# A change to a kernel

A Trainium2 kernel in raw Bass. Each change is traced through the code before it is run; then its result is given, and at the end why.

## The inputs

From the reference program:

~~~python
kernel_name = 'mk_lm_tower_d4_tok_ids1024_r4_bbac9d'
~~~

The reference program's inputs, by name, type and shape:

~~~text
x: int32 [8, 256]
L0_tok_weight: float32 [50257, 256]
L0_attn_ln1_g: float32 [256]
L0_attn_ln1_b: float32 [256]
L0_attn_ln2_g: float32 [256]
L0_attn_ln2_b: float32 [256]
L0_attn_Wr: float32 [256, 256]
L0_attn_Ww: float32 [256, 256]
L0_attn_Wk: float32 [256, 256]
L0_attn_Wv: float32 [256, 256]
L0_attn_Wo: float32 [256, 256]
L0_attn_time_decay: float32 [256]
L0_attn_time_first: float32 [256]
L0_attn_Wkey: float32 [1024, 256]
L0_attn_Wval: float32 [256, 1024]
L0_attn_Wrec: float32 [256, 256]
L0_ffn_gate_w: float32 [8, 256]
L0_ffn_w1: float32 [8, 256, 256]
L0_ffn_w2: float32 [8, 256, 256]
L0_ffn_w3: float32 [8, 256, 256]
L0_ffn_sw1: float32 [256, 256]
L0_ffn_sw2: float32 [256, 256]
L0_ffn_sw3: float32 [256, 256]
L0_ffn_expert_bias: float32 [8]
L1_attn_c_attn_w: float32 [768, 256]
L1_attn_c_attn_b: float32 [768]
L1_attn_q2l_w: float32 [32, 16]
L1_attn_q2l_b: float32 [32]
L1_attn_kv2l_w: float32 [32, 16]
L1_attn_kv2l_b: float32 [32]
L1_attn_l2o_w: float32 [16, 32]
L1_attn_l2o_b: float32 [16]
L1_attn_wqk_w: float32 [32, 32]
L1_attn_wqk_b: float32 [32]
L1_attn_cproj_w: float32 [256, 256]
L1_attn_cproj_b: float32 [256]
L1_ffn_router_w: float32 [256, 8]
L1_ffn_w_in: float32 [8, 256, 256]
L1_ffn_b_in: float32 [8, 256]
L1_ffn_w_out: float32 [8, 256, 256]
L1_ffn_b_out: float32 [8, 256]
L2_attn_Wq: float32 [256, 256]
L2_attn_bq: float32 [256]
L2_attn_Wk: float32 [256, 256]
L2_attn_bk: float32 [256]
L2_attn_Wv: float32 [256, 256]
L2_attn_bv: float32 [256]
L2_attn_Wo: float32 [256, 256]
L2_attn_bo: float32 [256]
L2_attn_idx_k: int32 [40]
L2_ffn_w_g: float32 [8, 256]
L2_ffn_c_fc: float32 [8, 256, 1024]
L2_ffn_c_proj: float32 [8, 1024, 256]
L3_attn_Wq: float32 [256, 256]
L3_attn_bq: float32 [256]
L3_attn_Wk: float32 [256, 256]
L3_attn_bk: float32 [256]
L3_attn_Wv: float32 [256, 256]
L3_attn_bv: float32 [256]
L3_attn_Wo: float32 [256, 256]
L3_attn_bo: float32 [256]
L3_attn_decay_params: float32 [16, 2]
L3_attn_mix_weights: float32 [16, 2]
L3_ffn_w_gate: float32 [1024, 256]
L3_ffn_w_up: float32 [1024, 256]
L3_ffn_w_down: float32 [256, 1024]
~~~

## The kernel

This version passes the check below. Parts that the changes do not touch are left out, as marked.

~~~python
from contextlib import ExitStack
import numpy as np
import concourse.bass as bass
from concourse import mybir
F32 = mybir.dt.float32
BF16 = mybir.dt.bfloat16
I32 = mybir.dt.int32
U32 = mybir.dt.uint32
ALU = mybir.AluOpType
ACT = mybir.ActivationFunctionType
AXX = mybir.AxisListType.X
ds = bass.ds
STAGES = 8
P = 128
D = 256
DC = D // P
B = 8
S = 256
ST = S // P
T = B * S
NT = T // P
# ... lines 22 to 69 left out
        last = pe.matmul(out, w[:, c, m0:m0 + m], xT[:, c, :], start=(c == 0), stop=(c == chunks - 1))
# ... lines 71 to 74 left out
        last = pe.matmul(out, xT[:, c, t * P:(t + 1) * P], w[:, c, :], start=(c == 0), stop=(c == chunks - 1))
# ... lines 76 to 103 left out
def embedding(nc, sh, x, table, load_next):
    BLK, QMAX, PART = 32, 31.0, 4
    NB = PART * D // BLK
    with ExitStack() as ctx, Signals(nc) as signals:
# ... lines 108 to 111 left out
        scale = sb("e_scale", [P, NB])
# ... lines 113 to 169 left out
def time_and_channel_mix(nc, sh, W, buf):
    FC = W["Wval"].shape[1]
    with ExitStack() as ctx, Signals(nc) as signals:
        sb = lambda name, shape, dt=F32: ctx.enter_context(nc.sbuf_tensor("a0_" + name, shape, dt))
        ps = lambda name, shape, dt=F32: ctx.enter_context(nc.psum_tensor("a0_" + name, shape, dt))
        sem = lambda name: signals("a0_" + name)
# ... lines 176 to 199 left out
        o_ready, key_ready, ksq_ready, rec_ready, trec_ready, val_ready = (
            sem(n) for n in ("o_ready", "key_ready", "ksq_ready", "rec_ready", "trec_ready", "val_ready"))
# ... lines 202 to 398 left out
K = 2
# ... lines 400 to 413 left out
def route(nc, sh, name, gate, kind, attn, bias=None):
    wt, attn_kind, attn_w = attn
    with ExitStack() as ctx, Signals(nc) as signals:
        sb = lambda n, shape, dt=F32: ctx.enter_context(nc.sbuf_tensor(f"{name}_{n}", shape, dt))
        ps = lambda n, shape, dt=F32: ctx.enter_context(nc.psum_tensor(f"{name}_{n}", shape, dt))
        sem = lambda n: signals(f"{name}_{n}")
        gw = sb("gw", [P, DC, E])
        bias_row = sb("bias", [P, E])
# ... lines 422 to 432 left out
        w2 = sb("w2", [P, K, NT])
# ... lines 434 to 444 left out
        w_in, var, rst, consts = sem("w_in"), sem("var"), sem("rst"), sem("consts")
# ... lines 446 to 449 left out
        with nc.Block() as block:
# ... lines 451 to 489 left out
            def _(a):
                a.drain().then_inc(xn_free, 2)
                with a.Fori(0, B // 2) as k:
                    for p in range(2):
                        a.wait_ge(turned_ready, k * 2 + p + 1)
                        a.copy(xT[p][:], turned[p][:]).then_inc(xT_ready, 1)
                        a.copy(sh.xn_all[:, ds(k * 2 * ST + p * ST, ST), :], xn[p][:]).then_inc(xn_free, 1)
# ... lines 497 to 499 left out
            def _(v):
# ... lines 501 to 521 left out
                v.wait_ge(w_in, 16 if bias is None else 32)
# ... lines 523 to 641 left out
def dispatch(g, sh, buf, sent, scaled=None, scaled_ready=None):
    for j in range(KT):
# ... lines 644 to 646 left out
        g.indirect_dma_start(out=buf, out_offset=bass.IndirectOffsetOnAxis(
            ap=sh.slot[:, j:j + 1].bitcast(U32), axis=0), in_=src, in_offset=None).then_inc(sent, 16)
# ... lines 649 to 651 left out
        if j % SCALED_GROUP == SCALED_GROUP - 1:
            v.drain().then_inc(scaled_ready, 1)
# ... lines 654 to 659 stand in the diff
        sem = lambda n: signals(f"{name}_{n}")
# ... lines 661 to 667 stand in the diff
        sg = sb("sg", [P, DC, TILE])
        hT = sb("hT", [P, DC, TILE])
# ... lines 670 to 672 left out
        p_u = [ps(f"p_u{p}", [P, DC, TILE]) for p in range(2)] if gated else None
        p_o = [ps(f"p_o{p}", [P, TB, D]) for p in range(2)]
# ... lines 675 to 696 stand in the diff
                    sp.dma_start(xin[p][:], sh.xn_all[:, ds(i * ST, ST), :]).then_inc(x_in[p], 16)
# ... lines 698 to 707 stand in the diff
                    for p in range(2):
                        load_sequence(p, p)
# ... lines 710 to 723 left out
            def _(pe):
                def turn_tile(i, k, p):
                    pe.wait_ge(x_in[p], k * 16 + 16)
# ... lines 727 to 733 stand in the diff
                    if gated:
                        for c in range(DC):
                            last = project(pe, p_u[p][:, c, :], w3[p], xT[p], c * P)
                        last.then_inc(u_ready, 1)
# ... lines 738 to 743 stand in the diff
                turn_tile(0, 0, 0)
                with pe.Fori(0, n_tiles // 2 - 1) as k:
# ... lines 746 to 750 left out
            def _(a):
                def copy_turned(i, p):
                    a.wait_ge(turned, i + 1)
                    a.copy(xT[p][:], p_t[p][:]).then_inc(xT_ready, 1)
                def store(i, p):
                    a.wait_ge(y_ready, i + 1)
                    a.dma_start(rows(obuf, i), y[p][:]).then_inc(stored[p], 16)
                def tile(i, p, first, ahead):
                    a.wait_ge(g_ready, i + 1)
                    if gated:
                        a.activation(sg[:], p_g[p][:], ACT.Silu).then_inc(sg_ready, 1)
# ... lines 762 to 768 stand in the diff
                    if not first:
                        store(i - 1, 1 - p)
                a.preload_act_table(ACT.Silu if gated else ACT.Gelu_apprx_tanh)
# ... lines 772 to 784 left out
            def _(v):
                def tile(i, k, p, reused):
                    if gated:
                        v.wait_ge(sg_ready, i + 1)
                        v.wait_ge(u_ready, i + 1)
                        v.tensor_tensor(hT[:], sg[:], p_u[p][:], ALU.mult).then_inc(h_ready, 1)
                    v.wait_ge(o_ready, i + 1)
                    if reused:
                        v.wait_ge(stored[p], k * 16)
                    if gated:
                        v.tensor_copy(y[p][:], p_o[p][:]).then_inc(y_ready, 1)
                    else:
                        v.tensor_tensor(y[p][:], p_o[p][:], bc(bo[p][:], [P, TB, D]), ALU.add).then_inc(y_ready, 1)
# ... lines 798 to 804 left out
H = 16
HD = D // H
# ... lines 807 to 876 left out
    wt.bq, wt.bk, wt.bo = sb("bq", [P, DC]), sb("bk", [P, DC]), sb("bo", [P, D])
    if kind == "latent":
        wt.bvf = sb("bvf", [P, DC])
        wt.bd_q, wt.bd_k, wt.bd_o = (sb(n, [P, 2, P]) for n in ("bd_q", "bd_k", "bd_o"))
        wt.bd_kv, wt.bd_qk = sb("bd_kv", [P, D]), sb("bd_qk", [P, P])
        wt.rot, wt.cos, wt.sin = sb("rot", [P, P]), sb("cos", [P, S]), sb("sin", [P, S])
        wt.bl_q, wt.bl_k, wt.bl_qk, wt.bl_o = (sb(n, [P, 1]) for n in ("bl_q", "bl_k", "bl_qk", "bl_o"))
        wt.bl_v = sb("bl_v", [P, LAT])
    else:
        wt.bv, wt.parity = sb("bv", [P, D]), sb("parity", [P, 2])
# ... lines 887 to 894 left out
def load_attention(sp, wt, kind, w, cleared, came):
    def load(dst, src, **how):
        sp.dma_start(dst, src, **how).then_inc(came, 16)
        loads.append(dst)
# ... lines 899 to 939 left out
def attention(nc, sh, name, kind, wt, results, shared=False, masks=None):
    latent, sparse, decayed = kind == "latent", kind == "sparse", kind == "decay"
    V = LAT if latent else HD
    CC = H * V // P
# ... lines 944 to 949 stand in the diff
        sem = lambda n: signals(f"{name}_{n}")
        stats, mv, rstd = sb("stats", [P, ST, 6]), sb("mv", [P, ST, 2]), sb("rstd", [P, ST, 1])
        xn = sb("xn", [P, ST, D])
        xT = sb("xT", [P, DC, S])
        Wq, Wk, Wv, Wo, bq, bk, bo = wt.Wq, wt.Wk, wt.Wv, wt.Wo, wt.bq, wt.bk, wt.bo
# ... lines 955 to 957 left out
        prT = [sb(f"prT{i}", [P, SW]) for i in range(2)]
# ... lines 959 to 964 left out
        A, Bk, Dk = (ps(n, [P, 2, 512]) for n in ("A", "B", "D"))
        C = ps("C", [P, 2, 512])
        halves = lambda bank: bank.rearrange("p (a s) -> p a s", a=2)
        chunks4 = lambda t: t[:].rearrange("p b (a s) -> p (b a) s", a=2)
        D0, D1, C1 = halves(Dk[:, 0, :]), halves(Dk[:, 1, :]), halves(C[:, 1, :])
        c_ps = chunks4(C)[:, 0:CC, :]
        z = {n: sem(n) for n in (
            "gathered0", "gathered1", "shared0", "shared1", "added", "var", "rst", "xn_ready", "turned", "xT_ready", "q_ps", "k_ps", "v_ps", "q_ready", "k_ready",
            "v_ready", "s_ps", "neg_ready", "exp_ready", "pT_ps", "pT_ready", "o_ps", "rden_ready", "rwide_ready", "r_ps",
            "ctx_read", "ctx_ready", "out_ps", "out_read", "consts")}
        if latent:
            qf, kf, vf = (sb(n, [P, DC, S]) for n in ("qf", "kf", "vf"))
            ql, kl, qr, t1, t2 = (sb(n, [P, 4, S]) for n in ("ql", "kl", "qr", "t1", "t2"))
            kr, qq = ([sb(f"{n}{p}", [P, 4, S]) for p in range(2)] for n in ("kr", "qq"))
            vl = [sb(f"vl{p}", [P, ST, H, LAT]) for p in range(2)]
            bvf, bd_q, bd_k, bd_kv, bd_o, bd_qk = wt.bvf, wt.bd_q, wt.bd_k, wt.bd_kv, wt.bd_o, wt.bd_qk
            rot, cos, sin = wt.rot, wt.cos, wt.sin
            bl_q, bl_k, bl_qk, bl_o, bl_v = wt.bl_q, wt.bl_k, wt.bl_qk, wt.bl_o, wt.bl_v
            mask = sb("mask", [P, SW])
            yT = sb("yT", [P, DC, S])
            z.update({n: sem(n) for n in (
                "ql_ps", "kl_ps", "vl_ps", "rq_ps", "rk_ps", "qk_ps", "vf_ready", "ql_ready",
                "kl_ready", "vl_ready", "qcos_ready", "kcos_ready", "qsin_ready", "ksin_ready", "qr_ready", "kr_ready",
                "qq_ready", "y_ps", "y_ready")})
            keys, qrows = kr, [qq, qq]
        else:
            qe, qo, kT = ([sb(f"{n}{p}", [P, DC, S]) for p in range(2)] for n in ("qe", "qo", "kT"))
# ... lines 992 to 998 stand in the diff
        if sparse:
# ... lines 1000 to 1007 left out
            headsel = sb("headsel", [H, D])
            smax, ssum = sb("smax", [P, ST, H]), sb("ssum", [P, ST, H])
            mwork, best8 = sb("mwork", [H, S]), sb("best8", [H, 8])
            mrow = [sb(f"mrow{p}", [H, S]) for p in range(2)]
# ... lines 1012 to 1015 left out
            z.update({n: sem(n) for n in (
# ... lines 1017 to 1030 left out
        with nc.Block() as block:
# ... lines 1032 to 1040 left out
            def _(g):
# ... lines 1042 to 1074 left out
                def widen(b):
                    g.wait_ge(z["rden_ready"], b + 1)
                    g.tensor_copy(rwide[:], rden[:].unsqueeze(3).broadcast_to([P, ST, H, V])).then_inc(z["rwide_ready"], 1)
                for b in range(B):
                    rstd_of(g, sh, mv, rstd, z["var"], z["rst"], b + 1)
                    if latent:
                        g.wait_ge(z["ql_ready"], b + 1)
                        g.tensor_tensor(t1[:], ql[:], bc(cos[:], [P, 4, S]), ALU.mult).then_inc(z["qcos_ready"], 1)
                        g.wait_ge(z["qcos_ready"], b + 1)
                        g.wait_ge(z["qsin_ready"], b + 1)
                        g.tensor_tensor(qr[:], t1[:], t2[:], ALU.add).then_inc(z["qr_ready"], 1)
                        g.wait_ge(z["kl_ready"], b + 1)
                        g.wait_ge(z["qr_ready"], b + 1)
                        g.tensor_tensor(t1[:], kl[:], bc(cos[:], [P, 4, S]), ALU.mult).then_inc(z["kcos_ready"], 1)
# ... lines 1089 to 1095 left out
            def _(pe):
                def scores(b, p, h):
                    c, r, odd = head_rows(h)
                    rows = slice(r, r + GROUP_ROWS)
                    for t in range(ST):
                        last = pe.matmul(A[:, h % 2, SCOL[t]:SCOL[t] + KEYS[t]], qrows[odd][p][rows, c, t * P:(t + 1) * P],
                                         keys[p][rows, c, 0:KEYS[t]], start=True, stop=True)
# ... lines 1103 to 1108 stand in the diff
                def turn_probs(b, h):
                    pe.wait_ge(z["exp_ready"], b * H + h + 1)
                    for t in range(ST):
                        for kb in range(KEYS[t] // P):
                            at = t * P if kb == 0 else S + (t * P if not latent else 0)
                            last = pe.transpose(Bk[:, h % 2, at:at + P], pr[h % 2][:, SCOL[t] + kb * P:SCOL[t] + (kb + 1) * P],
                                                sh.ident[:])
                    last.then_inc(z["pT_ps"], 1)
                def values(b, p, h):
                    pe.wait_ge(z["pT_ready"], b * H + h + 1)
                    c, r, odd = head_rows(h)
                    out = c_ps[r:r + GROUP_ROWS, c, :]
                    for kb in range(ST):
                        v_ = vl[p][:, kb, h, :] if latent else (ve, vo)[odd][p][:, kb, h // 2, :, :].rearrange("p a d -> p (a d)")
                        q0 = S - P if latent and kb else 0
                        last = pe.matmul(out[:, q0:S], v_, prT[h % 2][:, kb * S:kb * S + S - q0],
                                         start=(kb == 0 and (latent or not odd)),
                                         stop=(kb == ST - 1 and (latent or odd == 1)))
                    if h == H - 1:
                        last.then_inc(z["o_ps"], 1)
                def prepare(b, p, step):
                    if step == 4:
                        pe.wait_ge(z["xn_ready"], b + 1)
                        turn(pe, D0, xn, sh.ident[:]).then_inc(z["turned"], 1)
                        if sparse:
                            for c in range(DC):
                                for t in range(ST):
                                    last = pe.matmul(D1[:, c, 0:SAMPLES], xn[:, t, c * P:(c + 1) * P], pick[:, t, :],
                                                     start=(t == 0), stop=(t == ST - 1))
                            last.then_inc(z["xs_ps"], 1)
                    if step == 5:
                        pe.wait_ge(z["xT_ready"], b + 1)
# ... lines 1141 to 1161 stand in the diff
                                for j in range(4):
                                    blocks = stat in (bd_q, bd_k)
# ... lines 1164 to 1170 stand in the diff
                                    last = pe.matmul(Dk[:, t, c * D:(c + 1) * D], vf[:, c, t * P:(t + 1) * P], bd_kv[:],
                                                     start=True, stop=True)
                            last.then_inc(z["vl_ps"], 1)
                        return
                    if step == 7:
                        if sparse:
                            pe.wait_ge(z["xs_ready"], b + 1)
                        for t in range(ST):
                            last = project_rows(pe, D1[:, t, :], xT, Wv, t)
# ... lines 1180 to 1185 stand in the diff
                            for k in range(DC):
                                last = pe.matmul(C1[:, c, 64:65], Wv[:, k, c * P:(c + 1) * P], xsum[:, k:k + 1],
                                                 start=(k == 0), stop=(k == DC - 1))
                        last.then_inc(z["ks_ps"], 1)
                    if sparse and step in (10, 11):
                        t = step - 10
                        pe.wait_ge(z["kd_ready"], b + 1)
                        pe.wait_ge(z["v_ready"], b + 1)
                        if t:
                            pe.wait_ge(z["ss_read"], b * ST + 1)
                        else:
                            pe.wait_ge(z["k_ready"], b + 1)
# ... lines 1198 to 1202 left out
                    if sparse and step == 12:
                        pe.wait_ge(z["stand_ready"], b + 1)
                        for t in range(ST):
# ... lines 1206 to 1212 stand in the diff
                                last = pe.transpose(chunks4(Dk)[:, c, t * P:(t + 1) * P],
# ... lines 1214 to 1224 stand in the diff
                            for c in range(DC):
                                for j in range(2):
                                    last = pe.matmul(D0[:, c, :], bd_o[:, j, :], cT[:, 2 * c + j, :], start=(j == 0),
                                                     stop=(j == 1))
                            last.then_inc(z["y_ps"], 1)
                    if step == 3:
                        if latent:
                            pe.wait_ge(z["y_ready"], b + 1)
                        for t in range(ST):
                            last = project_rows(pe, (D1 if latent else C1)[:, t, :], yT if latent else cT, Wo, t)
                        last.then_inc(z["out_ps"], 1)
                def sequence(b, p, before, after):
                    for h in range(H):
# ... lines 1238 to 1254 stand in the diff
                            if h == 5 and before:
                                pe.wait_ge(z["out_read"], b)
                            prepare(b + 1, 1 - p, h)
                def first():
                    if sparse:
# ... lines 1260 to 1270 left out
            def _(a):
                def exps(b, p, h):
                    a.wait_ge(z["neg_ready"], b * H + h + 1)
                    for t in range(ST):
                        cols = slice(SCOL[t], SCOL[t] + KEYS[t])
                        src = sm[h % 2][:, cols] if latent or decayed else A[:, h % 2, cols]
                        a.activation(pr[h % 2][:, cols], src, ACT.Exp, bias=negmax[:, h, t:t + 1],
                                     accum_out=rsum[p][:, t, h:h + 1])
                    a.drain().then_inc(z["exp_ready"], 1)
                def copy_turned(b, h):
                    a.wait_ge(z["pT_ps"], b * H + h + 1)
                    a.copy(prT[h % 2][:], Bk[:, h % 2, 0:SW]).then_inc(z["pT_ready"], 1)
                def prepare(b, p, step):
                    if step == 4:
                        a.wait_ge(z["turned"], b + 1)
                        if sparse:
                            for c in range(DC):
                                a.activation(xT[:, c, :], D0[:, c, :], ACT.Identity, accum_out=xsum[:, c:c + 1])
                            a.drain().then_inc(z["xT_ready"], 1)
                            a.wait_ge(z["xs_ps"], b + 1)
                            a.copy(xsT[:], D1[:, :, 0:SAMPLES]).then_inc(z["xs_ready"], 1)
                        else:
# ... lines 1293 to 1318 stand in the diff
                                                    scale=float(HD) ** -0.5)
                        last.then_inc(z["q_ready"], 1)
                    if step == 6:
                        a.wait_ge(z["k_ps"], b + 1)
                        for c in range(DC):
                            last = a.activation(kT[p][:, c, :], D0[:, c, :], ACT.Identity, bias=bk[:, c:c + 1])
                        last.then_inc(z["k_ready"], 1)
                    if sparse and step == 8:
                        a.wait_ge(z["ks_ps"], b + 1)
                        for c in range(DC):
                            a.activation(ksT[:, c, :], C1[:, c, 0:SAMPLES], ACT.Identity, bias=bk[:, c:c + 1])
                            a.activation(meanT[p][:, 0, c:c + 1], C1[:, c, 64:65], ACT.Identity, bias=bvc[:, c:c + 1],
                                         scale=1.0 / S)
                        a.drain().then_inc(z["ks_ready"], 1)
                def tail(b, p, step):
                    if step == 0:
                        a.wait_ge(z["o_ps"], b + 1)
                        a.copy(ctx_raw[:], c_ps).then_inc(z["ctx_read"], 1)
                    if latent and step == 2:
                        a.wait_ge(z["y_ps"], b + 1)
                        a.activation(yT[:], D0, ACT.Identity, bias=bl_o[:, 0:1]).then_inc(z["y_ready"], 1)
                def sequence(b, p, before, after):
                    for h in range(H):
                        if h + 1 < H:
# ... lines 1343 to 1349 stand in the diff
                        if after:
                            prepare(b + 1, 1 - p, h)
                def first():
                    if not latent:
                        a.wait_ge(z["bqp_ready"], 1)
# ... lines 1355 to 1362 left out
            def _(v):
                def row_max(b, h):
                    v.wait_ge(z["s_ps"], b * H + h + 1)
# ... lines 1366 to 1373 left out
                    if latent:
                        for t in range(ST):
                            v.tensor_reduce(negmax[:, h, t:t + 1], src[:, SCOL[t]:SCOL[t] + KEYS[t]], AXX, ALU.max, negate=True)
                        v.drain().then_inc(z["neg_ready"], 1)
                    else:
                        v.tensor_reduce(negmax[:, h, :], src.rearrange("p (t k) -> p t k", t=ST), AXX, ALU.max,
                                        negate=True).then_inc(z["neg_ready"], 1)
                def copy_turned(b, h):
                    v.wait_ge(z["pT_ps"], b * H + h + 1)
                    v.tensor_copy(prT[h % 2][:], Bk[:, h % 2, 0:SW]).then_inc(z["pT_ready"], 1)
                def sum_samples(b, t):
                    v.wait_ge(z["ss_ps"], b * ST + t + 1)
                    for c in range(DC):
                        bank = (Dk[:, 0, :], C[:, 1, :])[c] if t == 0 else (Dk[:, 1, :], Dk[:, 0, :])[c]
                        src = bank[:, 0:8 * SAMPLES].rearrange("p (h u) -> p h u", u=SAMPLES)
# ... lines 1389 to 1407 left out
                def prepare(b, p, step):
# ... lines 1409 to 1419 left out
                    if step == 3:
                        v.wait_ge(z["rst"], b + 1)
                        for t in range(ST):
                            v.tensor_scalar(xn[:, t, :], sh.h[:, ds(b * ST + t, 1), :], mv[:, t, 0:1], rstd[:, t, 0:1],
                                            ALU.subtract, ALU.mult)
                        v.drain().then_inc(z["xn_ready"], 1)
# ... lines 1426 to 1447 stand in the diff
                            for t in range(ST):
                                v.tensor_tensor(dst[:, t, :, i, :], D1[:, t, :].rearrange("p (n a d) -> p n a d", a=2, d=HD)[:, :, i, :],
                                                bv[:].rearrange("p (n a d) -> p n a d", a=2, d=HD)[:, :, i, :], ALU.add)
                        v.drain().then_inc(z["v_ready"], 1)
                    if sparse:
# ... lines 1453 to 1474 left out
                        if step == 15:
                            v.tensor_scalar(mrow[p][:], mwork[:], NEG, None, ALU.is_equal)
                            v.drain().then_inc(z["rows_ready"], 1)
                def reciprocals(b, p):
                    v.wait_ge(z["exp_ready"], b * H + H)
                    v.reciprocal(rden[:], rsum[p][:]).then_inc(z["rden_ready"], 1)
                def tail(b, p, step):
                    if step == 1:
                        if sparse:
                            v.wait_ge(z["kept_ps"], b + 1)
# ... lines 1485 to 1487 left out
                        v.wait_ge(z["r_ps"], b + 1)
# ... lines 1489 to 1500 left out
                def sequence(b, p, before, after):
                    for h in range(H):
                        if h + 1 < H:
                            row_max(b, h + 1)
                        elif after:
# ... lines 1506 to 1512 stand in the diff
                        if after:
                            prepare(b + 1, 1 - p, h)
                def first():
                    if latent:
                        v.wait_ge(z["consts"], 1)
                    else:
# ... lines 1519 to 1524 left out
                        v.drain().then_inc(z["bqp_ready"], 1)
# ... lines 1526 to 1545 left out
def capacity_experts(nc, sh, buf, obuf, c_fc, c_proj, masks, decay_params, mix_weights):
# ... lines 1547 to 1552 left out
    with ExitStack() as ctx, Signals(nc) as signals:
        sb = lambda n, shape, dt=F32: ctx.enter_context(nc.sbuf_tensor("x2_" + n, shape, dt))
        ps = lambda n, shape, dt=F32: ctx.enter_context(nc.psum_tensor("x2_" + n, shape, dt))
        sem = lambda n: signals("x2_" + n)
# ... lines 1557 to 1566 left out
        x_in, wf_in, wp_in, stored = ([sem(f"{n}{p}") for p in range(2)] for n in ("x_in", "wf_in", "wp_in", "stored"))
        turned, xT_ready, g_ready, relu_ready, h_ready, o_ready, y_ready = (
            sem(n) for n in ("turned", "xT_ready", "g_ready", "relu_ready", "h_ready", "o_ready", "y_ready"))
        sent = sem("sent")
        decays = DecayMasks(nc, ctx, signals, masks, decay_params, mix_weights)
        rows = lambda m, e: m[ds(e * CAP, CAP), :].rearrange("(p t) d -> p t d", t=CB)
        with nc.Block() as block:
            @block.sync
            def _(sp):
                def load_x(e, p):
                    sp.dma_start(xin[p][:], rows(buf, e)).then_inc(x_in[p], 16)
                def load(e, p):
                    sp.dma_start(wf[p][:].rearrange("p c n -> p (c n)"), c_fc[ds(e, 1), :, :].rearrange("a p n -> (a p) n")
                                 ).then_inc(wf_in[p], 16)
                    sp.dma_start(wp[p][:].rearrange("p c n -> p (c n)"), c_proj[ds(e, 1), :, :].rearrange("a p n -> (a p) n")
                                 ).then_inc(wp_in[p], 16)
# ... lines 1583 to 1588 left out
                with sp.Fori(1, E // 2) as k:
                    for p in range(2):
                        sp.wait_ge(turned, k * 2 + (p - 1))
                        load_x(k * 2 + p, p)
                        sp.wait_ge(o_ready, k * (2 * CB) + (p - 1) * CB)
# ... lines 1594 to 1599 left out
            def _(pe):
# ... lines 1601 to 1607 left out
                def expert(e, k, p, ahead):
# ... lines 1609 to 1620 left out
                    pe.wait_ge(h_ready, e * GROUPS + GROUPS)
                    pe.wait_ge(wp_in[p], k * 16 + 16)
                    for t in range(CB):
                        if t >= 2:
                            pe.wait_ge(y_ready, e * CB + t - 1)
# ... lines 1626 to 1628 left out
                        last.then_inc(o_ready, 1)
# ... lines 1630 to 1636 left out
            def _(a):
                def copy_turned(e, p):
# ... lines 1639 to 1641 left out
                    a.copy(xT[p][:, :, 4 * P:CAP], p_t[DC][:, 0:DC, :]).then_inc(xT_ready, 1)
                def store(e, p):
                    a.wait_ge(y_ready, e * CB + CB)
                    a.dma_start(rows(obuf, e), y[p][:]).then_inc(stored[p], 16)
                def expert(e, p, first, ahead):
                    for n in range(GROUPS):
                        a.wait_ge(g_ready, e * GROUPS + n + 1)
                        if n >= GB:
                            a.wait_ge(h_ready, e * GROUPS + n - GB + 1)
# ... lines 1651 to 1668 left out
            def _(v):
                def expert(e, k, p, reused):
                    for n in range(GROUPS):
                        f, half = n // 2, n % 2
                        v.wait_ge(relu_ready, e * GROUPS + n + 1)
                        v.tensor_tensor(hT[:, f, half * HALF:(half + 1) * HALF], r[n % GB][:], r[n % GB][:], ALU.mult
                                        ).then_inc(h_ready, 1)
                    if reused:
                        v.wait_ge(stored[p], k * 16)
                    for t in range(CB):
                        v.wait_ge(o_ready, e * CB + t + 1)
                        v.tensor_copy(y[p][:, t, :], p_o[t % 2][:]).then_inc(y_ready, 1)
# ... lines 1681 to 1686 left out
def quantised_ffn(nc, sh, w_gate, w_up, w_down):
# ... lines 1688 to 1693 left out
    with ExitStack() as ctx, Signals(nc) as signals:
        sb = lambda n, shape, dt=F32: ctx.enter_context(nc.sbuf_tensor("q_" + n, shape, dt))
        ps = lambda n, shape, dt=F32: ctx.enter_context(nc.psum_tensor("q_" + n, shape, dt))
        sem = lambda n: signals("q_" + n)
# ... lines 1698 to 1715 left out
        w_in, asum_ready, wsum_ready, var, rst, halves_set = (
            sem(n) for n in ("w_in", "asum_ready", "wsum_ready", "var", "rst", "halves_set"))
        wq_ready, xq_ready, turned, xT_ready, g_ready, u_ready, sg_ready, bank_free, pq_ready, pT_ps, pT_ready, d_ready = (
# ... lines 1719 to 1729 left out
        with nc.Block() as block:
# ... lines 1731 to 1741 left out
            def _(pe):
# ... lines 1743 to 1763 left out
                def step(n, p, ahead):
# ... lines 1765 to 1770 left out
                    pe.wait_ge(pT_ready, n + 1)
# ... lines 1772 to 1777 left out
            def _(a):
# ... lines 1779 to 1784 left out
                def gated(n, p):
# ... lines 1786 to 1791 left out
                def step(n, p, ahead):
                    if ahead:
                        gated(n + 1, 1 - p)
                    a.wait_ge(pT_ps, n + 1)
                    a.copy(pqT[p][:], p_T[p][:]).then_inc(pT_ready, 1)
                blocks(a, lambda: gated(0, 0), step)
            @block.vector
            def _(v):
# ... lines 1800 to 1821 left out
                v.wait_ge(w_in, 48)
# ... lines 1823 to 1841 left out
                def levels(n, p):
                    for i in range(HALVES):
                        half = sg[p][:, i * HALF:(i + 1) * HALF]
                        v.wait_ge(sg_ready, n * HALVES + i + 1)
                        v.wait_ge(u_ready, n * HALVES + i + 1)
# ... lines 1847 to 1922 left out
def _chunked(*mats):
    parts = [m.reshape(m.shape[0], -1, 128, m.shape[2]).transpose(0, 2, 1, 3).reshape(m.shape[0], 128, -1)
             for m in mats]
    return np.ascontiguousarray(np.concatenate(parts, axis=2))
def kernel(**inputs):
# ... lines 1928 to 1936 left out
        arrays[name] = np.ascontiguousarray(turned(a[name]))
    arrays["L0_ffn_experts"] = _chunked(*(turned(np.concatenate([a[f"L0_ffn_w{m}"], a[f"L0_ffn_sw{m}"][None]]))
# ... lines 1939 to 1945 stand in the diff
    angle = (np.arange(S, dtype=np.float32)[None, :]
             * (1.0 / 10000.0 ** (2.0 * pair / LAT)).astype(np.float32)[:, None]).astype(np.float32)
# ... lines 1948 to 1961 left out
~~~

## The check

Each version is built for the chip and then run in the instruction-level simulator with its race detector on. The run must end, and the outputs must be finite and agree with the reference within bounds. A version can fail by a data race, a semaphore race, a deadlock, NaN or inf, wrong values, a read of memory that it has not written, or a refusal by the build. The simulator fills memory that was never written with NaN and refuses most reads of bytes that still belong to an earlier tile.

## Change 1, to the kernel above

~~~diff
--- before.py
+++ after.py
@@ -654,6 +654,7 @@
 def expert_tiles(nc, sh, name, buf, obuf, wts, n_tiles, gated, b_out=None):
     NM = 3 if gated else 2
     WCOLS = wts.shape[2]
+    W2 = WCOLS - DC * D
     with ExitStack() as ctx, Signals(nc) as signals:
         sb = lambda n, shape, dt=F32: ctx.enter_context(nc.sbuf_tensor(f"{name}_{n}", shape, dt))
         ps = lambda n, shape, dt=F32: ctx.enter_context(nc.psum_tensor(f"{name}_{n}", shape, dt))
@@ -661,7 +662,7 @@
         wbuf = [sb(f"w{p}", [P, WCOLS]) for p in range(2)]
         w1 = [w[:, 0:DC * D].rearrange("p (c n) -> p c n", c=DC) for w in wbuf]
         w3 = [w[:, DC * D:2 * DC * D].rearrange("p (c n) -> p c n", c=DC) for w in wbuf]
-        w2 = [w[:, (NM - 1) * DC * D:NM * DC * D].rearrange("p (c n) -> p c n", c=DC) for w in wbuf]
+        w2 = [w[:, W2:WCOLS].rearrange("p (c n) -> p c n", c=DC) for w in wbuf]
         bo = [sb(f"bo{p}", [P, D]) for p in range(2)] if not gated else None
         xin = [sb(f"xin{p}", [P, TB, D]) for p in range(2)]
         xT = [sb(f"xT{p}", [P, DC, TILE]) for p in range(2)]
@@ -675,22 +676,26 @@
         scaled = sb("scaled", [P, KT, D]) if gated else None
         scaled_ready, sent = sem("scaled_ready"), sem("sent")
         x_in = [sem(f"x_in{p}") for p in range(2)]
-        w_in = [sem(f"w_in{p}") for p in range(2)]
+        w_in, w2_in = ([sem(f"{n}{p}") for p in range(2)] for n in ("w_in", "w2_in"))
         stored = [sem(f"stored{p}") for p in range(2)]
         turned, xT_ready, g_ready, u_ready, sg_ready, h_ready, o_ready, y_ready, bank_free = (
             sem(n) for n in ("turned", "xT_ready", "g_ready", "u_ready", "sg_ready", "h_ready", "o_ready", "y_ready",
                              "bank_free"))
         rows = lambda m, i: m[ds(i * TILE, TILE), :].rearrange("(p t) d -> p t d", t=TB)
-        W_DMAS = 1 if gated else 2
+        W2_DMAS = 1 if gated else 2
         with nc.Block() as block:
             @block.sync
             def _(sp):
-                def load(i, p):
+                def load(i, p, before_w2=None):
                     e = sp.value_load(sh.tile_expert[0:1, ds(i, 1)], min_val=0, max_val=wts.shape[0] - 1)
-                    sp.dma_start(wbuf[p][:], wts[ds(e, 1), :, :].rearrange("a p n -> (a p) n")).then_inc(w_in[p], 16)
+                    matrices = wts[ds(e, 1), :, :].rearrange("a p n -> (a p) n")
+                    sp.dma_start(wbuf[p][:, 0:W2], matrices[:, 0:W2]).then_inc(w_in[p], 16)
+                    if before_w2:
+                        before_w2()
+                    sp.dma_start(wbuf[p][:, W2:WCOLS], matrices[:, W2:WCOLS]).then_inc(w2_in[p], 16)
                     if not gated:
                         sp.dma_start(bo[p][:], b_out[ds(e, 1), :].rearrange("a n -> (a n)").partition_broadcast(P)
-                                     ).then_inc(w_in[p], 16)
+                                     ).then_inc(w2_in[p], 16)
                 def load_x(i, p):
                     sp.dma_start(xin[p][:], rows(buf, i)).then_inc(x_in[p], 16)
                 def load_sequence(i, p):
@@ -698,10 +703,12 @@
                 def reload(k, p, rows_of):
                     sp.wait_ge(turned, k * 2 + (p - 1))
                     rows_of(k * 2 + p, p)
-                    sp.wait_ge(o_ready, k * 2 + (p - 1))
-                    if not gated:
-                        sp.wait_ge(y_ready, k * 2 + (p - 1))
-                    load(k * 2 + p, p)
+                    sp.wait_ge(u_ready if gated else h_ready, k * 2 + (p - 1))
+                    def used():
+                        sp.wait_ge(o_ready, k * 2 + (p - 1))
+                        if not gated:
+                            sp.wait_ge(y_ready, k * 2 + (p - 1))
+                    load(k * 2 + p, p, used)
                 for p in range(2):
                     load(p, p)
                 if gated:
@@ -727,7 +734,7 @@
                     turn(pe, p_t[p], xin[p], sh.ident[:]).then_inc(turned, 1)
                 def tile(i, k, p, ahead):
                     pe.wait_ge(xT_ready, i + 1)
-                    pe.wait_ge(w_in[p], k * (16 * W_DMAS) + 16 * W_DMAS)
+                    pe.wait_ge(w_in[p], k * 16 + 16)
                     for c in range(DC):
                         last = project(pe, p_g[p][:, c, :], w1[p], xT[p], c * P)
                     last.then_inc(g_ready, 1)
@@ -738,6 +745,7 @@
                     if ahead:
                         turn_tile(i + 1, k + p, 1 - p)
                     pe.wait_ge(h_ready, i + 1)
+                    pe.wait_ge(w2_in[p], k * (16 * W2_DMAS) + 16 * W2_DMAS)
                     for t in range(TB):
                         last = project_rows(pe, p_o[p][:, t, :], hT, w2[p], t)
                     last.then_inc(o_ready, 1)
@@ -762,7 +770,7 @@
                     else:
                         for c in range(DC):
                             last = a.activation(hT[:, c, :], p_g[p][:, c, :], ACT.Gelu_apprx_tanh,
-                                                bias=wbuf[p][:, 4 * D + c:4 * D + c + 1])
+                                                bias=wbuf[p][:, W2 - DC + c:W2 - DC + c + 1])
                         last.then_inc(h_ready, 1)
                     if ahead:
                         copy_turned(i + 1, 1 - p)
@@ -944,6 +952,7 @@
     KEYS = [P * (t + 1) if latent else S for t in range(ST)]
     SCOL = [sum(KEYS[:t]) for t in range(ST)]
     SW = sum(KEYS)
+    ACT_COPIES = [not sparse or h >= 7 for h in range(H)]
     with ExitStack() as ctx, Signals(nc) as signals:
         sb = lambda n, shape, dt=F32: ctx.enter_context(nc.sbuf_tensor(f"{name}_{n}", shape, dt))
         ps = lambda n, shape, dt=F32: ctx.enter_context(nc.psum_tensor(f"{name}_{n}", shape, dt))
@@ -992,7 +1001,7 @@
             ve, vo = ([sb(f"{n}{p}", [P, ST, H // 2, 2, HD]) for p in range(2)] for n in ("ve", "vo"))
             bv, parity = wt.bv, wt.parity
             bqp = sb("bqp", [P, 2, DC])
-            z.update({n: sem(n) for n in ("bqp_ready",)})
+            z.update({n: sem(n) for n in ("bqp_ready", "qo_ready")})
             keys, qrows = kT, [qe, qo]
         if latent or decayed:
             sm = [sb(f"sm{i}", [P, SW]) for i in range(2)]
@@ -1103,6 +1112,8 @@
                     last.then_inc(z["s_ps"], 1)
                 def first_scores(b, p):
                     pe.wait_ge(z["qq_ready" if latent else "q_ready"], b + 1)
+                    if not latent:
+                        pe.wait_ge(z["qo_ready"], b + 1)
                     pe.wait_ge(z["kr_ready" if latent else "k_ready"], b + 1)
                     pe.wait_ge(z["vl_ready" if latent else "v_ready"], b + 1)
                     scores(b, p, 0)
@@ -1141,21 +1152,21 @@
                         for c in range(DC):
                             last = project(pe, (D1 if latent else C1)[:, c, :], Wq, xT, c * P)
                         last.then_inc(z["q_ps"], 1)
-                    if step == 6:
+                    if step == (5 if latent else 6):
                         for c in range(DC):
                             last = project(pe, D0[:, c, :], Wk, xT, c * P)
                         last.then_inc(z["k_ps"], 1)
                     if latent:
                         whole = chunks4(Dk)
-                        if step == 7:
+                        if step == 6:
                             pe.wait_ge(z["q_ready"], b + 1)
                             for c in range(DC):
                                 last = project(pe, D1[:, c, :], Wv, xT, c * P)
                             last.then_inc(z["v_ps"], 1)
                         for at, src, stat, ready, done in (
-                                (8, qf, bd_q, ("k_ready", "vf_ready"), "ql_ps"), (9, kf, bd_k, ("ql_ready",), "kl_ps"),
-                                (11, ql, rot, ("vl_ready",), "rq_ps"), (12, kl, rot, ("qsin_ready",), "rk_ps"),
-                                (13, qr, bd_qk, ("qr_ready", "ksin_ready"), "qk_ps")):
+                                (7, qf, bd_q, ("k_ready", "vf_ready"), "ql_ps"), (8, kf, bd_k, ("ql_ready",), "kl_ps"),
+                                (10, ql, rot, ("vl_ready",), "rq_ps"), (11, kl, rot, ("qsin_ready",), "rk_ps"),
+                                (12, qr, bd_qk, ("qr_ready", "ksin_ready"), "qk_ps")):
                             if step == at:
                                 for n in ready:
                                     pe.wait_ge(z[n], b + 1)
@@ -1164,7 +1175,7 @@
                                     last = pe.matmul(whole[:, j, :], stat[:, j % 2, :] if blocks else stat[:],
                                                      src[:, j // 2 if blocks else j, :], start=True, stop=True)
                                 last.then_inc(z[done], 1)
-                        if step == 10:
+                        if step == 9:
                             pe.wait_ge(z["kl_ready"], b + 1)
                             for t in range(ST):
                                 for c in range(DC):
@@ -1180,6 +1191,7 @@
                         last.then_inc(z["v_ps"], 1)
                     if sparse and step == 8:
                         pe.wait_ge(z["q_ready"], b + 1)
+                        pe.wait_ge(z["qo_ready"], b + 1)
                         for c in range(DC):
                             project(pe, C1[:, c, 0:SAMPLES], Wk, xsT, c * P)
                         for c in range(DC):
@@ -1206,7 +1218,12 @@
                             last = pe.transpose(D1[0:H, 0, t * P:(t + 1) * P], smax[:, t, :], sh.ident[:])
                         last.then_inc(z["m_ps"], 1)
                 def tail(b, p, step):
-                    if step == 0:
+                    if sparse and step == 0:
+                        pe.wait_ge(z["rows_ready"], b + 1)
+                        for c in range(DC):
+                            last = pe.matmul(D1[:, c, :], headsel[:, c * P:(c + 1) * P], mrow[p][:], start=True, stop=True)
+                        last.then_inc(z["kept_ps"], 1)
+                    if step == 1:
                         pe.wait_ge(z["rwide_ready"], b + 1)
                         for t in range(ST):
                             for c in range(CC):
@@ -1214,11 +1231,6 @@
                                                     rwide[:, t, :, :].rearrange("p h v -> p (h v)")[:, c * P:(c + 1) * P],
                                                     sh.ident[:])
                         last.then_inc(z["r_ps"], 1)
-                        if sparse:
-                            pe.wait_ge(z["rows_ready"], b + 1)
-                            for c in range(DC):
-                                last = pe.matmul(D1[:, c, :], headsel[:, c * P:(c + 1) * P], mrow[p][:], start=True, stop=True)
-                            last.then_inc(z["kept_ps"], 1)
                     if step == 2:
                         pe.wait_ge(z["ctx_ready"], b + 1)
                         if latent:
@@ -1238,17 +1250,16 @@
                         turn_probs(b, h)
                         if h + 2 < H:
                             scores(b, p, h + 2)
-                        elif after:
-                            if h + 2 == H:
-                                first_scores(b + 1, 1 - p)
-                            else:
-                                scores(b + 1, 1 - p, 1)
                         if h >= 1:
                             if h == 1 and before:
                                 pe.wait_ge(z["ctx_read"], b)
                             values(b, p, h - 1)
                         elif before:
                             values(b - 1, 1 - p, H - 1)
+                        if after and h + 2 == H:
+                            first_scores(b + 1, 1 - p)
+                        elif after and h + 2 > H:
+                            scores(b + 1, 1 - p, 1)
                         if before:
                             tail(b - 1, 1 - p, h)
                         if after:
@@ -1293,26 +1304,25 @@
                             a.copy(xT[:], D0).then_inc(z["xT_ready"], 1)
                     if latent:
                         for at, dst, src, bias, came, done in (
-                                (5, qf, D1, bq, "q_ps", "q_ready"), (6, kf, D0, bk, "k_ps", "k_ready"),
-                                (7, vf, D1, bvf, "v_ps", "vf_ready")):
+                                (5, qf, D1, bq, "q_ps", "q_ready"), (5, kf, D0, bk, "k_ps", "k_ready"),
+                                (6, vf, D1, bvf, "v_ps", "vf_ready")):
                             if step == at:
                                 a.wait_ge(z[came], b + 1)
                                 for c in range(DC):
                                     last = a.activation(dst[:, c, :], src[:, c, :], ACT.Identity, bias=bias[:, c:c + 1])
                                 last.then_inc(z[done], 1)
                         for at, dst, bias, came, done in (
-                                (8, ql, bl_q, "ql_ps", "ql_ready"), (9, kl, bl_k, "kl_ps", "kl_ready"),
-                                (13, qq[p], bl_qk, "qk_ps", "qq_ready")):
+                                (7, ql, bl_q, "ql_ps", "ql_ready"), (8, kl, bl_k, "kl_ps", "kl_ready"),
+                                (12, qq[p], bl_qk, "qk_ps", "qq_ready")):
                             if step == at:
                                 a.wait_ge(z[came], b + 1)
                                 a.activation(dst[:], chunks4(Dk), ACT.Identity, bias=bias[:, 0:1]).then_inc(z[done], 1)
                         return
                     if step == 5:
                         a.wait_ge(z["q_ps"], b + 1)
-                        for i, q in enumerate((qe[p], qo[p])):
-                            for c in range(DC):
-                                last = a.activation(q[:, c, :], C1[:, c, :], ACT.Identity, bias=bqp[:, i, c:c + 1],
-                                                    scale=parity[:, i:i + 1])
+                        for c in range(DC):
+                            last = a.activation(qe[p][:, c, :], C1[:, c, :], ACT.Identity, bias=bqp[:, 0, c:c + 1],
+                                                scale=parity[:, 0:1])
                         if sparse:
                             for c in range(DC):
                                 last = a.activation(qs[:, c, :], C1[:, c, :], ACT.Identity, bias=bqs[:, c:c + 1],
@@ -1343,7 +1353,7 @@
                             exps(b, p, h + 1)
                         elif after:
                             exps(b + 1, 1 - p, 0)
-                        if latent or decayed:
+                        if ACT_COPIES[h]:
                             copy_turned(b, h)
                         if before:
                             tail(b - 1, 1 - p, h)
@@ -1426,22 +1436,28 @@
                         v.tensor_tensor(sh.h[:, ds(b * ST, ST), :], sh.h[:, ds(b * ST, ST), :], bc(bo[:], [P, ST, D]), ALU.add)
                         v.drain()
                     if latent:
-                        if step == 10:
+                        if step == 9:
                             v.wait_ge(z["vl_ps"], b + 1)
                             v.tensor_tensor(vl[p][:].rearrange("p t h l -> p (t h) l"),
                                             Dk[:].rearrange("p a (h l) -> p (a h) l", l=LAT),
                                             bc(bl_v[:], [P, ST * H, LAT]), ALU.add).then_inc(z["vl_ready"], 1)
-                        if step == 11:
+                        if step == 10:
                             v.wait_ge(z["rq_ps"], b + 1)
                             v.tensor_tensor(t2[:], chunks4(Dk), bc(sin[:], [P, 4, S]), ALU.mult).then_inc(z["qsin_ready"], 1)
-                        if step == 12:
+                        if step == 11:
                             v.wait_ge(z["rk_ps"], b + 1)
                             v.tensor_tensor(kr[p][:], chunks4(Dk), bc(sin[:], [P, 4, S]), ALU.mult).then_inc(z["ksin_ready"], 1)
                             v.drain()
-                        if step == 13:
+                        if step == 12:
                             v.wait_ge(z["kcos_ready"], b + 1)
                             v.tensor_tensor(kr[p][:], kr[p][:], t1[:], ALU.add).then_inc(z["kr_ready"], 1)
                         return
+                    if step == 5:
+                        v.wait_ge(z["q_ps"], b + 1)
+                        for c in range(DC):
+                            last = v.tensor_scalar(qo[p][:, c, :], C1[:, c, :], parity[:, 1:2], bqp[:, 1, c:c + 1],
+                                                   ALU.mult, ALU.add)
+                        last.then_inc(z["qo_ready"], 1)
                     if step == 7:
                         v.wait_ge(z["v_ps"], b + 1)
                         for i, dst in enumerate((ve[p], vo[p])):
@@ -1506,7 +1522,7 @@
                             row_max(b + 1, 0)
                         if h == H - 1:
                             reciprocals(b, p)
-                        if sparse:
+                        if not ACT_COPIES[h]:
                             copy_turned(b, h)
                         if before:
                             tail(b - 1, 1 - p, h)
@@ -1939,7 +1955,7 @@
                                           for m in (1, 3, 2)))
     b_in = a["L1_ffn_b_in"].reshape(E, DC, P).transpose(0, 2, 1)
     arrays["L1_ffn_experts"] = np.ascontiguousarray(np.concatenate(
-        [_chunked(a["L1_ffn_w_in"], a["L1_ffn_w_out"]), b_in], axis=2))
+        [_chunked(a["L1_ffn_w_in"]), b_in, _chunked(a["L1_ffn_w_out"])], axis=2))
     arrays["L2_ffn_c_fc"] = _chunked(a["L2_ffn_c_fc"])
     arrays["L2_ffn_c_proj"] = _chunked(a["L2_ffn_c_proj"])
     pair = np.arange(P) % LAT // 2
~~~

### Trace

1. The diff, hunk by hunk.
   - expert_tiles: adds `W2`; moves the `w2` view; splits the weight load over `w_in` and `w2_in`. `reload` now waits on u_ready/h_ready first and on o_ready later. PE waits on `w2_in` before the w2 matmuls. The bias columns move.
   - attention: `ACT_COPIES` lets ScalarE do the prT copies for sparse h >= 7. `qo` moves from ScalarE to VectorE under `qo_ready`, and PE waits on it in first_scores and sparse step 8.
   - Latent steps move one earlier, with the k projection at step 5. `kept_ps` stays at tail step 0, and `r_ps` moves to step 1. first_scores moves after values.
   - kernel: host array order becomes w_in, b_in, w_out.

2. Does the weight layout agree with its views? Gated: WCOLS = 3*512 = 1536 and W2 = 1024, so w2 is 1024:1536 and w3 512:1024. The host order `(1, 3, 2)` places w2 last. Ungated: WCOLS = 512+2+512 = 1026 and W2 = 514. The bias is at `W2 - DC + c` = 512, 513, and the host puts b_in between the matrices. The w3 slice is unused there. Layout closes.

3. Is w1 overwritten while still in use? Tile i = 2k+p reuses the slot of tile i-2, and the wait is for i-1 = 2k+p-1. For k=1, p=0 that is u_ready >= 1: tile 0's u matmuls follow its g matmuls on PE. Ungated, h_ready >= 1 comes after ScalarE has read the bias columns, and that activation had waited for g_ready. The second part waits for o_ready >= 1, plus y_ready for `bo`. Closes.

4. Are the counts of the weight semaphores right? w_in gains 16 per trip, and PE waits `k * 16 + 16`: 16, 32, and so on. Ungated w2_in gains 32 per trip and is waited at 32, 64, so only full sums pass. The Trainium skill warns about two DMAs in flight on one semaphore; here both must land for 32, and the next pair is issued only after o_ready, which follows PE's wait. VectorE reads `bo` after o_ready, which comes after that wait. Closes.

5. Latent steps. Step 5 writes D1 (q) and D0 (k) after xT_ready, so D0's transpose has been read; `out_read` is still waited at h == 5. Step 6 writes v into D1 after q_ready. Step 7 fills all of Dk after k_ready and vf_ready. Steps 8 to 12 keep their waits, and the readers in ScalarE and VectorE moved by the same one step. ScalarE step 5 runs q then k, as PE does. qq_ready comes at step 12, before first_scores at h=14. Closes.

6. Tail order. At step 0 sparse `kept_ps` writes D1 after rows_ready. At step 1 `r_ps` has CC = 2 chunks for sparse, so it uses bank D0. VectorE waits for both at its step 1. Closes.

7. `qo` on VectorE: `v.tensor_scalar(qo[p][:, c, :], C1[:, c, :], parity[:, 1:2], bqp[:, 1, c:c + 1], ...)` has one PSUM input and two fp32 pointer scalars, which is legal. PE waits on qo_ready before step 8 rewrites C1, and in first_scores before qo is read. However, ScalarE's qe activation and this instruction both wait only on q_ps, and both read bank C[:, 1]. Nothing orders them. The Trainium skill's PSUM page says two engines reading one bank and quadrant at once collide on the chip, reads included. Whether the check counts two reads as a conflict is not printed. This stays open as a possible failure.

8. Sparse prT copies. Both engines now increment one semaphore: `a.copy(prT[h % 2][:], Bk[:, h % 2, 0:SW]).then_inc(z["pT_ready"], 1)` for h = 7..15, and `v.tensor_copy(...).then_inc(z["pT_ready"], 1)` for h = 0..6. PE's `values` waits `b * H + h + 1`, a running count that needs increments in order of h.
   First handover, h = 6 to 7: VectorE runs row_max(7), copy(6), then row_max(8). ScalarE at h=7 runs exps(8) before copy(7), and exps(8) waits on neg_ready from row_max(8). VectorE is strict FIFO by the skill, so copy(6) precedes copy(7). This handover is ordered.

9. Second handover, (b,15) on ScalarE to (b+1,0) on VectorE. Take b=0. ScalarE at h=15 runs `exps(b + 1, 1 - p, 0)`, whose drain raises exp_ready to 17, and only then `copy_turned(0, 15)`, which waits pT_ps >= 16. PE, having done turn_probs(0,15), values(0,14) (which waits pT_ready >= 15) and scores(1,1), enters the next sequence. There turn_probs(1,0) waits exp_ready >= 17, which is already satisfied, and raises pT_ps to 17. Next come scores(1,2) and `values(b - 1, 1 - p, H - 1)`, which waits pT_ready >= 16.
   VectorE at h=0 of b=1 runs row_max(1,1), which waits for s_ps of (1,1), already issued by PE at h=15. It then runs copy_turned(1,0), which waits pT_ps >= 17.

10. Does anything make VectorE's copy(1,0) follow ScalarE's copy(0,15)? Its chain is PE turn_probs(1,0), then exp_ready 17, then ScalarE exps(1,0), which is before copy(0,15). The s_ps chain passes through values(0,14), that is count 15, not 16. reciprocals waits exp_ready 16. VectorE's printed step 15 only builds mrow. ScalarE's later exps(1,1) comes after copy(0,15), but VectorE's copy(1,0) does not wait on it. The outer loop lines are left out; no barrier between sequences is printed.

11. Following it through: with pT_ready at 15, either copy can supply count 16. If VectorE's comes first, values(0,15) starts on prT[1] while ScalarE is still writing it. In the previous version all sparse copies were VectorE's, so the queue ordered them; the split removes that. The first_scores move does not help, since values(0,14) waits only for 15.

12. Remaining: space growth is nil apart from semaphores. No new read of unwritten bytes was found: qo is written before qo_ready, and bqp is written by VectorE itself.

13. Weighing: the pT_ready wait that two unordered increments can meet stands on the printed lines at every sparse sequence boundary. The unordered double read of C1 comes earlier in time, but counts only if reads alone are a conflict. The underlying prT[1] access is the consequence of the first. A semaphore race is the likeliest first report.

Verdict before the run: it fails with a semaphore race (chance of passing: 14 in 100).

### Result

The version failed with a data race.

~~~text
PsumBankConflict: PSUM bank conflict (core 0): Activation READ(a2_C) and the earlier DVE READ(a2_C) both use PSUM bank 7, partitions 0-31, and nothing orders them: the earlier instruction is DVE instruction #1240 and engine Activation is only synchronized with DVE instructions through #1237.
Prior Instruction I-6951 : DVE TensorScalarPtr out=[dt.float32@a2_qo0_set+256:[[512, 128], [1, 256]]] in=[dt.float32@a2_C_set+768:[[1024, 128], [1, 256]], dt.float32@a2_parity_set+1:[[2, 128], [1, 1]], dt.float32@a2_bqp_set+3:[[4, 128], [1, 1]]] op0=AluOpType.mult reverse0=False op1=AluOpType.add reverse1=False apply_transpose=False is_tensor_scalar_addr=False is_scalar_tensor_tensor=False is_tensor_tensor_scan=False negate_second_output=False  update:S[a2_qo_ready]++1
Current Instruction I-6411 : ACT Activation wait:S[a2_q_ps]>=1 out=[dt.float32@a2_qe0_set:[[512, 128], [1, 256]]] in=[dt.float32@a2_C_set+512:[[1024, 128], [1, 256]], dt.float32@a2_bqp_set:[[4, 128], [1, 1]], dt.float32@a2_parity_set:[[2, 128], [1, 1]], 0] func=ActivationFunctionType.Identity 
~~~

## Trying a fix

Step 7 found it: Activation I-6411 (qe) and DVE I-6951 (qo, #1240) share bank 7 after `q_ps` alone. VectorE needs to wait on `q_ready`, which also covers `qs`. Steps 9 to 11's unordered `pT_ready` handover needs VectorE to wait for ScalarE's last copy.

~~~diff
--- before.py
+++ after.py
@@ -1454,5 +1454,5 @@
                         return
                     if step == 5:
-                        v.wait_ge(z["q_ps"], b + 1)
+                        v.wait_ge(z["q_ready"], b + 1)
                         for c in range(DC):
                             last = v.tensor_scalar(qo[p][:, c, :], C1[:, c, :], parity[:, 1:2], bqp[:, 1, c:c + 1],
@@ -1524,4 +1524,6 @@
                             reciprocals(b, p)
                         if not ACT_COPIES[h]:
+                            if before and ACT_COPIES[h - 1]:
+                                v.wait_ge(z["pT_ready"], b * H + h)
                             copy_turned(b, h)
                         if before:
~~~

`q_ready` follows every ScalarE read of C1, so the `qo` reads come last, and PE still waits on `qo_ready` before rewriting C1. The wait at h = 0 puts count b*H + 1 after ScalarE's count b*H. Neither wait closes a cycle: ScalarE's step 5 and its copy of h = 15 need only VectorE work queued earlier. The left-out lines of `first` and of the sequence loop carry the remaining risk. Chance of passing: 84 in 100.

The patched version passed the check.

The pass, not on a chip, shows both waits build without a race or deadlock; neither was tested alone. The first cures the bank conflict and gives up the overlap of ScalarE's `qe` and `qs` reads with VectorE's `qo` read. The second orders the two copies at a sequence boundary, at the cost of their overlap there. Separate semaphores for the two engines' copies, in the printed `copy_turned` and `values`, could mend that handover instead.

## Why change 1 failed

The deciding rule, stated by the message and by the Trainium skill's PSUM page: two engines may not access one bank and quadrant together, reads included. The page measured ScalarE-read with VectorE-read raising `PSUM_COLLISION`, at disjoint columns too, with wrong data. A chip would therefore be harmed where the reads overlap (not run on one here). In the earlier kernel ScalarE computed both `qe` and `qo`, so one queue ordered the reads.

The trace in hindsight. Step 7 reached the right pair, then left the matter open because it was "not printed" whether two reads count. The PSUM page it cited says that on the chip they do. The check's list names data races without mentioning PSUM banks, and only the result shows that such a pair is reported as one. The page's rule alone was reason to treat the step as a fault.

Step 13 then ranked this pair below `pT_ready`, although it noted that the pair comes earlier in time. The message has `q_ps` >= 1 and `qe0`, the first sequence, before any sequence boundary.

The second fault, steps 8 to 11, holds on the printed lines: ScalarE's copy for h = 15 and VectorE's for the next h = 0 can each supply count 16. No run shows it, since the failing run stopped earlier. The patched version does not have it: at h = 0 of a later sequence VectorE waits for `pT_ready` at `b * H + h`, 16 for b = 1, so its own increment comes after the one that `values` counts for h = 15.

To carry over. When part of a PSUM evacuation moves from one engine to another, check that the two engines' accesses to the same bank and quadrant are ordered by a semaphore, even if both only read and their columns differ.
